# A change to a kernel

A Trainium2 kernel in Tile for eight cores. Each change is traced through the code before it is run; then its result is given, and at the end why.

## The inputs

From the reference program:

~~~python
kernel_name = 'mk_decoder_preln_d1_seqx_r4_de38f0'
~~~

The reference program's inputs, by name, type and shape, before any split over the cores:

~~~text
x: bfloat16 [2, 1024, 256]
ctx_768: bfloat16 [2, 64, 192]
L0_attn_Wq: bfloat16 [256, 256]
L0_attn_Wk: bfloat16 [256, 256]
L0_attn_Wv: bfloat16 [256, 256]
L0_attn_Wo: bfloat16 [256, 256]
L0_attn_W_down_kv: bfloat16 [256, 64]
L0_attn_W_up_k: bfloat16 [64, 256]
L0_attn_W_up_v: bfloat16 [64, 256]
L0_xattn_q_w: bfloat16 [256, 256]
L0_xattn_q_b: bfloat16 [256]
L0_xattn_kv_w: bfloat16 [192, 512]
L0_xattn_kv_b: bfloat16 [512]
L0_xattn_proj_w: bfloat16 [256, 256]
L0_xattn_proj_b: bfloat16 [256]
L0_ffn_Wr: bfloat16 [256, 16]
L0_ffn_Wg: bfloat16 [16, 256, 128]
L0_ffn_Wu: bfloat16 [16, 256, 128]
L0_ffn_Wd: bfloat16 [16, 128, 256]
L0_ffn_Sg: bfloat16 [256, 256]
L0_ffn_Su: bfloat16 [256, 256]
L0_ffn_Sd: bfloat16 [256, 256]
~~~

## The kernel

This version passes the check below.

~~~python
import ml_dtypes
import numpy as np
import concourse.bass as bass
from concourse import mybir
from concourse.libnrt import PhysicalAddress, get_dma_mask_from_physical, logical_to_physical_core_id
ACT = mybir.ActivationFunctionType
ALU = mybir.AluOpType
AX = mybir.AxisListType
F32 = mybir.dt.float32
BF = mybir.dt.bfloat16
F16 = mybir.dt.float16
U32 = mybir.dt.uint32
RATE = 0.01 * 0.01
SHIFT = 30.0
EPS = 1e-5
def input_shard_spec():
    return {"x": ("core_a", None, None), "ctx_768": ("core_a", None, None)}
def _tables():
    j = np.arange(1024, dtype=np.float64)
    f = np.zeros((4, 128, 1160), np.float64)
    for r in range(4):
        up = (j + 256 * r < 1024).astype(np.float64)
        up[:256] = 1.0
        plus = up * np.exp(-RATE * j)
        minus = (1 - up) * np.exp(RATE * (j - 1024))
        cols = np.r_[0:256, 392:1160]
        f[r, :64, cols] = plus[:, None]
        f[r, 64:, cols] = minus[:, None]
        f[r, 64:, 256:384] = np.exp(RATE * j[:128])
        f[r, :, 384:392] = (1.0 / (plus + minus)).reshape(8, 128).T
    i = np.arange(256, dtype=np.float64)
    sg = np.exp(RATE * np.stack([i, -i])) / 16.0
    g = np.repeat(sg, 64, axis=0)
    k = np.arange(128)
    small = np.zeros((128, 154))
    small[:, 0:128] = np.minimum(1.0, np.exp(2 * RATE * (k[:, None] - k[None, :])))
    small[k, 128 + k // 16] = 1
    small[k, 136 + k // 64] = 1
    small[:, 138:154] = np.arange(16)
    sel = np.zeros((128, 8, 2, 64))
    for h in range(16):
        sel[h, h // 2, h % 2, :] = -1
    f32 = lambda a, *s: np.ascontiguousarray(a.reshape(*s), dtype=np.float32)
    return (
        f32(f, 512, 1160),
        f32(g, 128, 256),
        f32(small, 128, 154),
        np.ascontiguousarray(sel.reshape(128, 1024)).astype(ml_dtypes.bfloat16),
        np.eye(128, dtype=np.float16),
        np.eye(128).astype(ml_dtypes.bfloat16),
    )
def kernel(tc, ins, outs):
    nc = tc.nc
    out = outs[0]
    V, S, G, T, SP = nc.vector, nc.scalar, nc.gpsimd, nc.tensor, nc.sync
    ftab, gtab, stab, selt, idt, idbt = [
        nc.inline_tensor(a, name=f"tab{n}") for n, a in enumerate(_tables())
    ]
    from contextlib import ExitStack
    with ExitStack() as es:
        cp = es.enter_context(tc.tile_pool(name="const", bufs=1))
        wp = es.enter_context(tc.tile_pool(name="work", bufs=2))
        fp = es.enter_context(tc.tile_pool(name="ffn", bufs=3))
        pp_ = es.enter_context(tc.tile_pool(name="probs", bufs=10))
        ps_o = es.enter_context(tc.tile_pool(name="ps_o", bufs=1, space=bass.MemoryType.PSUM))
        ps_m = es.enter_context(tc.tile_pool(name="ps_m", bufs=2, space=bass.MemoryType.PSUM))
        es_s = es.enter_context(ExitStack())
        ps_s = es_s.enter_context(tc.tile_pool(name="ps_s", bufs=2, space=bass.MemoryType.PSUM))
        def ctile(shape, dt, name):
            return cp.tile(shape, dt, name=name, tag=name)
        def mps(shape, dt=F32):
            return ps_m.tile(shape, dt, name="mps", tag="mps")
        x = ins["x"]
        pid = SP.partition_id()
        r4 = SP.snap(pid % 4)
        xr = [ctile([128, 2, 256], BF, f"xr{p}") for p in range(4)]
        def load_x(p):
            SP.dma_start(
                out=xr[p][:],
                in_=x[0, bass.ds(((r4 + p) % 4) * 256, 256), :].rearrange("(t p) d -> p t d", p=128),
            )
        def load(eng, shape, src, name, dt=BF):
            t = ctile(shape, dt, name)
            eng.dma_start(out=t[:], in_=src)
            return t
        wupk = ctile([128, 256], BF, "wupk")
        wupv = ctile([128, 256], BF, "wupv")
        fac = ctile([128, 1160], F32, "fac")
        mhalf = ctile([128, 2], F32, "mhalf")
        V.memset(mhalf[:], -0.5)
        ident = load(S, [128, 128], idt[:, :], "ident", F16)
        wk = load(S, [128, 2, 256], ins["L0_attn_Wk"].rearrange("(p j) n -> p j n", j=2), "wk")
        wv = load(S, [128, 2, 256], ins["L0_attn_Wv"].rearrange("(p j) n -> p j n", j=2), "wv")
        load_x(0)
        wd_ = load(G, [128, 2, 64], ins["L0_attn_W_down_kv"].rearrange("(m p) c -> p m c", p=128), "wdn")
        gt = load(G, [128, 256], gtab[:, :], "gt", F32)
        S.dma_start(out=wupk[0:64, :], in_=ins["L0_attn_W_up_k"][:, :])
        wq = load(SP, [128, 2, 256], ins["L0_attn_Wq"].rearrange("(p j) n -> p j n", j=2), "wq")
        small = load(S, [128, 154], stab[:, :], "small", F32)
        wact = ctile([128, 2], F32, "wact")
        S.activation(out=wact[:], in_=mhalf[:], func=ACT.Exp)
        mt, mk, mv_, iota = small[:, 0:128], small[:, 128:136], small[:, 136:138], small[:, 138:154]
        load_x(1)
        load_x(2)
        SP.dma_start(out=fac[:, 0:392], in_=ftab[bass.ds(r4 * 128, 128), 0:392])
        load_x(3)
        SP.dma_start(out=fac[:, 392:1160], in_=ftab[bass.ds(r4 * 128, 128), 392:1160])
        SP.dma_start(out=wupv[0:64, :], in_=ins["L0_attn_W_up_v"][:, :])
        SP.dma_start(out=wupv[64:128, :], in_=ins["L0_attn_W_up_v"][:, :])
        identb = load(SP, [128, 128], idbt[:, :], "identb", BF)
        ctx = load(SP, [64, 192], ins["ctx_768"][0], "ctx")
        kvw = ctile([128, 2, 512], BF, "kvw")
        SP.dma_start(out=kvw[:, 0, :], in_=ins["L0_xattn_kv_w"][0:128, :])
        SP.dma_start(out=kvw[0:64, 1, :], in_=ins["L0_xattn_kv_w"][128:192, :])
        brow = ctile([128, 4, 256], BF, "brow")
        wo = load(SP, [128, 2, 256], ins["L0_attn_Wo"].rearrange("(c p) n -> p c n", p=128), "wo")
        qw = load(SP, [128, 2, 256], ins["L0_xattn_q_w"].rearrange("(p j) n -> p j n", j=2), "qw")
        pw = load(SP, [128, 2, 256], ins["L0_xattn_proj_w"].rearrange("(c p) n -> p c n", p=128), "pw")
        sel = load(SP, [128, 8, 128], selt.rearrange("p (a b) -> p a b", a=8), "sel", BF)
        wr = load(SP, [128, 2, 16], ins["L0_ffn_Wr"].rearrange("(p j) e -> p j e", j=2), "wr")
        sgw = load(SP, [128, 2, 256], ins["L0_ffn_Sg"].rearrange("(p j) n -> p j n", j=2), "sgw")
        suw = load(SP, [128, 2, 256], ins["L0_ffn_Su"].rearrange("(p j) n -> p j n", j=2), "suw")
        sdw = load(SP, [128, 2, 256], ins["L0_ffn_Sd"].rearrange("(c p) n -> p c n", p=128), "sdw")
        wg, wu, wd = [], [], []
        for q in range(4):
            es4 = slice(4 * q, 4 * q + 4)
            wg.append(load(SP, [128, 4, 2, 128], ins["L0_ffn_Wg"][es4].rearrange("e (p j) n -> p e j n", j=2), f"wg{q}"))
            wu.append(load(SP, [128, 4, 2, 128], ins["L0_ffn_Wu"][es4].rearrange("e (p j) n -> p e j n", j=2), f"wu{q}"))
            wd.append(load(SP, [128, 4, 256], ins["L0_ffn_Wd"][es4].rearrange("e f n -> f e n"), f"wd{q}"))
        PEN = mybir.EngineType
        warm = ctile([128, 2], F32, "warm")
        V.memset(warm[:], 1.0)
        G.tensor_tensor(out=warm[:], in0=warm[:], in1=mhalf[:], op=ALU.pow)
        V.memset(wupk[64:128, :], 0.0)
        zer = ctile([128, 512], F16, "zer")
        V.memset(zer[:], 0.0)
        vaug = ctile([128, 8, 16, 17], F16, "vaug")
        V.memset(vaug[:, :, :, 16:17], 1.0)
        def ln_stats(srcs, name):
            n = len(srcs)
            fin = ln_front(srcs, name)
            return fin()
        def ln_front(srcs, name):
            n = len(srcs)
            st = wp.tile([128, n, 6], F32, name="st" + name, tag="st" + name)
            mv = wp.tile([128, n, 2], F32, name="mvv" + name, tag="mvv" + name)
            ve = wp.tile([128, n], F32, name="ve" + name, tag="ve" + name)
            rs = wp.tile([128, n], F32, name="rs" + name, tag="rs" + name)
            for i in range(n):
                V.bn_stats(out=st[:, i], in_=srcs[i])
            for i in range(n):
                V.bn_aggr(out=mv[:, i], in_=st[:, i])
            V.tensor_scalar(out=ve[:], in0=mv[:, :, 1], scalar1=EPS, scalar2=None, op0=ALU.add)
            def fin():
                G.tensor_tensor(out=rs[:], in0=ve[:], in1=mhalf[:, 0:n], op=ALU.pow)
                return [(mv[:, i, 0:1], rs[:, i : i + 1]) for i in range(n)]
            return fin
        def ln_apply(src, mean, rs, name, eng=V):
            xh = wp.tile([128, 256], F16, name="xh" + name, tag="xh" + name)
            eng.tensor_scalar(out=xh[:], in0=src, scalar1=mean, scalar2=rs, op0=ALU.subtract, op1=ALU.mult)
            return xh
        def ln_nb(mean, rs, name):
            nb = wp.tile([128, 1], F32, name="nb" + name, tag="nb" + name)
            V.tensor_scalar(out=nb[:], in0=mean, scalar1=rs, scalar2=-1.0, op0=ALU.mult, op1=ALU.mult)
            return nb
        def ln_apply_act(src, rs, nb, name):
            xh = wp.tile([128, 256], F16, name="xh" + name, tag="xh" + name)
            S.activation(out=xh[:], in_=src, func=ACT.Identity, bias=nb[:], scale=rs)
            return xh
        def ln_T(tp, xh):
            for j in range(2):
                T.transpose(tp[:, j, :], xh[:].rearrange("p (d j) -> p j d", j=2)[:, j, :], ident[:])
        def layernorm_T(src):
            ((mean, rs),) = ln_stats([src], "c")
            xh = ln_apply(src, mean, rs, "c")
            yield
            tp = mps([128, 2, 128], F16)
            ln_T(tp, xh)
            return tp
        xT = [ctile([128, 2, 256], F16, f"xT{p}") for p in range(4)]
        lat = [ctile([128, 256], F16, f"lat{p}") for p in range(4)]
        latb = ctile([128, 128], F16, "latb")
        qT = [ctile([128, 2, 128], F16, f"qT{t}") for t in range(2)]
        qa = [ctile([128, 16, 128], F16, f"qa{t}") for t in range(2)]
        bd = ctile([128, 2, 8, 2, 64], F16, "bd")
        wkvT = ctile([128, 2, 2, 128], F16, "wkvT")
        wkd = ctile([128, 2, 2, 64], F16, "wkd")
        def q_proj(t):
            qp = mps([128, 2, 128])
            for c in range(2):
                for j in range(2):
                    T.matmul(qp[:, c, :], wq[:, j, c * 128 : (c + 1) * 128], xT[0][:, j, t * 128 : (t + 1) * 128], start=(j == 0), stop=(j == 1))
            (V.tensor_copy if t else S.copy)(out=qT[t][:], in_=qp[:])
        def q_absorb(t, g):
            if t == 0 and g < 2:
                qp = ps_o.tile([128, 4, 128], F32, name=f"qp{g}", tag=f"o{g}")
            else:
                qp = mps([128, 4, 128])
            c = g // 2
            for hh in range(4):
                T.matmul(qp[:, hh, :], bd[:, c, 4 * (g % 2) + hh].rearrange("p a c -> p (a c)"), qT[t][:, c, :])
            V.tensor_tensor(out=qa[t][:, 4 * g : 4 * g + 4, :], in0=qp[:], in1=gt[:, t * 128 : (t + 1) * 128].unsqueeze(1).to_broadcast([128, 4, 128]), op=ALU.mult)
        def fcol(p):
            return 0 if p == 0 else 392 + (p - 1) * 256
        def lat_mm(p, cols, dup=False):
            lo, hi = cols
            lp = mps([128, hi - lo])
            for j in range(2):
                T.matmul(lp[:], wkd[:, j].rearrange("p a c -> p (a c)"), xT[p][:, j, lo:hi], start=(j == 0), stop=(j == 1))
            V.tensor_tensor(out=lat[p][:, lo:hi], in0=lp[:], in1=fac[:, fcol(p) + lo : fcol(p) + hi], op=ALU.mult)
            if dup:
                V.tensor_tensor(out=latb[:], in0=lp[:], in1=fac[:, 256:384], op=ALU.mult)
        def v_up(p):
            vp = mps([128, 2, 256])
            for t in range(2):
                T.matmul(vp[:, t, :], lat[p][:, t * 128 : t * 128 + 128], wupv[:])
            V.tensor_tensor(out=vaug[:, 2 * p : 2 * p + 2, :, 0:16], in0=vp[:].rearrange("p t (h d) -> p t h d", d=16), in1=fac[:, 384 + 2 * p : 386 + 2 * p].unsqueeze(2).unsqueeze(3).to_broadcast([128, 2, 16, 16]), op=ALU.mult)
        def dummy(n, rhs=None):
            rhs = zer[:] if rhs is None else rhs
            wt = ps_o.tile([128, 512], F32, name="wt", tag="o1")
            for _ in range(n):
                T.matmul(wt[:, 0 : rhs.shape[-1]], zer[:, 0:128], rhs)
        def prologue():
            dummy(5)
            tp = ps_s.tile([128, 2, 512], F32, name="s", tag="s")[:, 0].rearrange("p (m j d) -> p m j d", m=2, j=2)
            for m in range(2):
                for j in range(2):
                    T.matmul(tp[:, m, j, :], wk[:, j, m * 128 : (m + 1) * 128], ident[:], start=True, stop=False)
                    T.matmul(tp[:, m, j, :], wv[:, j, m * 128 : (m + 1) * 128], ident[:], start=False, stop=True)
            S.copy(out=wkvT[:], in_=tp)
            upT = mps([128, 2, 64])
            for c in range(2):
                T.matmul(upT[:, c, :], wupk[:, c * 128 : (c + 1) * 128], ident[:, 0:64])
            def mkbd(c):
                V.tensor_tensor(out=bd[:, c, :, 0, :], in0=upT[:, c, :].unsqueeze(1).to_broadcast([128, 8, 64]), in1=mk.unsqueeze(2).to_broadcast([128, 8, 64]), op=ALU.mult)
            def dupbd(c):
                V.tensor_copy(out=bd[:, c, :, 1, :], in_=bd[:, c, :, 0, :])
            dummy(1)
            wps = ps_s.tile([128, 2, 512], F32, name="s", tag="s")[:, 0, 0:128].rearrange("p (j c) -> p j c", j=2)
            for j in range(2):
                for m in range(2):
                    T.matmul(wps[:, j, :], wkvT[:, m, j, :], wd_[:, m, :], start=(m == 0), stop=(m == 1))
            S.copy(out=wkd[:], in_=wps.unsqueeze(2).to_broadcast([128, 2, 2, 64]))
            (s0,) = ln_stats([xr[0][:, 0, :]], "a0")
            (s1,) = ln_stats([xr[0][:, 1, :]], "a1")
            mkbd(0)
            xh0 = ln_apply(xr[0][:, 0, :], *s0, "a0")
            tp0 = mps([128, 2, 128], F16)
            ln_T(tp0, xh0)
            S.copy(out=xT[0][:, :, 0:128], in_=tp0[:])
            xh1 = ln_apply(xr[0][:, 1, :], *s1, "a1")
            tp1 = mps([128, 2, 128], F16)
            ln_T(tp1, xh1)
            dummy(2, xh1[:])
            dupbd(0)
            fin1 = ln_front([xr[1][:, 0, :], xr[1][:, 1, :]], "b1")
            b0, b1 = fin1()
            V.tensor_copy(out=xT[0][:, :, 128:256], in_=tp1[:])
            q_proj(0)
            mkbd(1)
            nbs = [ln_nb(*b, f"b1{i}") for i, b in enumerate((b0, b1))]
            xb = [ln_apply_act(xr[1][:, i, :], b[1], nbs[i], f"b1{i}") for i, b in enumerate((b0, b1))]
            q_absorb(0, 0)
            lat_mm(0, (128, 256))
            q_absorb(0, 1)
            tr(1, xb)
            dupbd(1)
        sts, xhs = {}, {}
        def st(p):
            sts[p] = ln_stats([xr[p][:, 0, :], xr[p][:, 1, :]], f"b{p}")
        def xh(p):
            xhs[p] = [ln_apply(xr[p][:, i, :], *sts[p][i], f"b{p}{i}", G if p == 3 else V) for i in range(2)]
        def tr(p, xhs):
            tp = mps([128, 2, 256], F16)
            for i in range(2):
                ln_T(tp[:, :, i * 128 : (i + 1) * 128], xhs[i])
            V.tensor_copy(out=xT[p][:], in_=tp[:])
        o_ps = {}
        def open_o(t):
            o = ps_o.tile([128, 16, 17], F32, name=f"o{t}", tag=f"o{t}")
            T.matmul(o[:].rearrange("p h d -> p (h d)"), zer[:, 0:128], zer[:, 0:272], start=True, stop=False, skip_group_check=True)
            o_ps[t] = o
        sd = [ctile([128, 16, 128], F32, f"sd{t}") for t in range(2)]
        def keys(t, kt):
            return latb[:] if (t == 1 and kt == 0) else lat[kt // 2][:, (kt % 2) * 128 : (kt % 2) * 128 + 128]
        def diag(t, g):
            ds = mps([128, 4, 128]) if t == 0 else ps_o.tile([128, 4, 128], F32, name="ds", tag="o0")
            T.matmul(ds[:].rearrange("p h q -> p (h q)"), keys(t, t), qa[t][:, 4 * g : 4 * g + 4, :].rearrange("p h q -> p (h q)"))
            V.tensor_tensor(out=sd[t][:, 4 * g : 4 * g + 4, :], in0=ds[:], in1=mt.unsqueeze(1).to_broadcast([128, 4, 128]), op=ALU.mult)
        def attn_p(t, kt, half):
            if kt == t:
                src = sd[t][:, 8 * half : 8 * half + 8, :].rearrange("p h q -> p (h q)")
            else:
                s = ps_s.tile([128, 2, 512], F32, name="s", tag="s")
                for gi in range(2):
                    g = 2 * half + gi
                    T.matmul(s[:, gi, :], keys(t, kt), qa[t][:, 4 * g : 4 * g + 4, :].rearrange("p h q -> p (h q)"))
                src = s[:].rearrange("p a n -> p (a n)")
            pr = pp_.tile([128, 8, 128], BF, name="pr", tag="pr")
            S.activation(out=pr[:].rearrange("p h q -> p (h q)"), in_=src, func=ACT.Exp, bias=-SHIFT)
            return pr
        def attn_o(t, kt, half, pr, last):
            for hh in range(8):
                h = half * 8 + hh
                T.matmul(o_ps[t][:, h, :], pr[:, hh, :], vaug[:, kt, h, :], start=False, stop=last, skip_group_check=True)
        def attn(t, kt, last):
            for half in range(2):
                attn_o(t, kt, half, attn_p(t, kt, half), last)
        def normalise(o, t, name):
            rl = wp.tile([128, 16], F32, name="rl", tag="rl")
            V.reciprocal(out=rl[:], in_=o[:, :, 16])
            on = wp.tile([128, 256], F16, name="on", tag="on")
            V.tensor_tensor(out=on[:].rearrange("p (h d) -> p h d", d=16), in0=o[:, :, 0:16], in1=rl[:].unsqueeze(2).to_broadcast([128, 16, 16]), op=ALU.mult)
            yield
            tp = mps([128, 2, 128], F16)
            for c in range(2):
                T.transpose(tp[:, c, :], on[:, c * 128 : (c + 1) * 128], ident[:])
            oT = wp.tile([128, 2, 128], F16, name="oT", tag="oT")
            V.tensor_copy(out=oT[:], in_=tp[:])
            yield
            return oT
        kbd = ctile([128, 2, 512], F16, "kbd")
        vbd = ctile([128, 8, 34], F16, "vbd")
        brow_ld = [(0, ins["L0_xattn_q_b"][:].unsqueeze(0)), (1, ins["L0_xattn_kv_b"][0:256].unsqueeze(0)), (2, ins["L0_xattn_kv_b"][256:512].unsqueeze(0)), (3, ins["L0_xattn_proj_b"][:].unsqueeze(0))]
        mpad = [ctile([128, 128], BF, f"mpad{t}") for t in range(2)]
        ones = ctile([128, 128], F16, "ones")
        cT = ctile([128, 2, 2, 64], BF, "cT")
        def more_consts():
            G.memset(kvw[64:128, 1, :], 0.0)
            G.memset(brow[:], 0.0)
            for i, src in brow_ld:
                SP.dma_start(out=brow[0:1, i, :], in_=src)
            G.memset(ones[:], 1.0)
            G.memset(cT[:], 0.0)
            for t in range(2):
                G.memset(mpad[t][:], 0.0)
        def cross_prep():
            ctp = mps([128, 2, 64], BF)
            T.transpose(ctp[:, 0, :], ctx[:, 0:128], identb[0:64, 0:64])
            T.transpose(ctp[0:64, 1, :], ctx[:, 128:192], identb[0:64, 0:64])
            V.tensor_copy(out=cT[:, 0, :, :], in_=ctp[:, 0, :].unsqueeze(1).to_broadcast([128, 2, 64]))
            V.tensor_copy(out=cT[0:64, 1, :, :], in_=ctp[0:64, 1, :].unsqueeze(1).to_broadcast([64, 2, 64]))
            yield
            for gg in range(2):
                kp = mps([128, 64])
                for c in range(2):
                    T.matmul(kp[:], kvw[:, c, gg * 128 : (gg + 1) * 128], cT[:, c, 0, :], start=(c == 0), stop=False)
                T.matmul(kp[:], brow[:, 1, gg * 128 : (gg + 1) * 128], ones[:, 0:64], start=False, stop=True)
                V.tensor_tensor(out=kbd[:, gg].rearrange("p (h k) -> p h k", k=64), in0=kp[:].unsqueeze(1).to_broadcast([128, 8, 64]), in1=mk.unsqueeze(2).to_broadcast([128, 8, 64]), op=ALU.mult)
            yield
            vp = mps([128, 256])
            for c in range(2):
                T.matmul(vp[:], cT[:, c].rearrange("p a k -> p (a k)"), kvw[:, c, 256:512], start=(c == 0), stop=False)
            T.matmul(vp[:], ones[:], brow[:, 2, :], start=False, stop=True)
            v5 = vbd[:].rearrange("p a (b d) -> p a b d", d=17)
            for b in range(2):
                V.tensor_scalar(out=v5[:, :, b, 0:16], in0=vp[:].rearrange("p (a b d) -> p a b d", b=2, d=16)[:, :, b, :], scalar1=mv_[:, b : b + 1], scalar2=None, op0=ALU.mult)
                V.tensor_copy(out=v5[:, :, b, 16:17], in_=mv_[:, b : b + 1].unsqueeze(1).to_broadcast([128, 8, 1]))
        x2 = [ctile([128, 256], F32, f"x2_{t}") for t in range(2)]
        xT3 = [ctile([128, 2, 128], F16, f"xT3_{t}") for t in range(2)]
        cw = [ctile([128, 16], F16, f"cw{t}") for t in range(2)]
        def chain(t):
            oT = yield from normalise(o_ps[t], t, "a")
            ap = mps([128, 256])
            for c in range(2):
                T.matmul(ap[:], oT[:, c, :], wo[:, c, :], start=(c == 0), stop=(c == 1))
            x1 = wp.tile([128, 256], F32, name="x1", tag="x1")
            V.tensor_tensor(out=x1[:], in0=ap[:], in1=xr[0][:, t, :], op=ALU.add)
            tp = yield from layernorm_T(x1[:])
            x2T = wp.tile([128, 2, 128], F16, name="x2T", tag="x2T")
            V.tensor_copy(out=x2T[:], in_=tp[:])
            yield
            qp = mps([128, 2, 128])
            for gg in range(2):
                for j in range(2):
                    T.matmul(qp[:, gg, :], qw[:, j, gg * 128 : (gg + 1) * 128], x2T[:, j, :], start=(j == 0), stop=False)
                T.matmul(qp[:, gg, :], brow[:, 0, gg * 128 : (gg + 1) * 128], ones[:], start=False, stop=True)
            q2 = wp.tile([128, 2, 128], F16, name="q2", tag="q2")
            V.tensor_scalar(out=q2[:], in0=qp[:], scalar1=0.25, scalar2=None, op0=ALU.mult)
            yield
            for gg in range(2):
                sn = mps([128, 8, 64])
                T.matmul(sn[:].rearrange("p h k -> p (h k)"), q2[:, gg, :], kbd[:, gg, :])
                V.tensor_reduce(out=mpad[t][:, gg * 8 : gg * 8 + 8], in_=sn[:], axis=AX.X, op=ALU.max)
            yield
            mtp = mps([128, 128], BF)
            T.transpose(mtp[:], mpad[t][:], identb[:])
            mT = wp.tile([128, 128], BF, name="mT", tag="mT")
            V.tensor_copy(out=mT[:], in_=mtp[:])
            yield
            p2 = wp.tile([128, 8, 128], BF, name="p2", tag="p2")
            for gg in range(2):
                st = mps([128, 4, 128])
                for a in range(4):
                    T.matmul(st[:, a, :], kbd[:, gg, a * 128 : (a + 1) * 128], q2[:, gg, :], start=True, stop=False)
                    T.matmul(st[:, a, :], sel[:, gg * 4 + a, :], mT[:], start=False, stop=True)
                S.activation(out=p2[:, gg * 4 : gg * 4 + 4, :], in_=st[:], func=ACT.Exp)
                yield
            o2 = mps([128, 16, 17])
            for a in range(8):
                T.matmul(o2[:, 2 * a : 2 * a + 2, :].rearrange("p h d -> p (h d)"), p2[:, a, :], vbd[:, a, :])
            oT2 = yield from normalise(o2, t, "b")
            pp = mps([128, 256])
            for c in range(2):
                T.matmul(pp[:], oT2[:, c, :], pw[:, c, :], start=(c == 0), stop=False)
            T.matmul(pp[:], ones[:], brow[:, 3, :], start=False, stop=True)
            V.tensor_tensor(out=x2[t][:], in0=pp[:], in1=x1[:], op=ALU.add)
            yield
            tp = yield from layernorm_T(x2[t][:])
            V.tensor_copy(out=xT3[t][:], in_=tp[:])
            yield
            rp = mps([128, 16])
            for j in range(2):
                T.matmul(rp[:], xT3[t][:, j, :], wr[:, j, :], start=(j == 0), stop=(j == 1))
            lg = wp.tile([128, 16], F32, name="lg", tag="lg")
            V.tensor_copy(out=lg[:], in_=rp[:])
            m8 = wp.tile([128, 8], F32, name="m8", tag="m8")
            V.max(out=m8[:], in_=lg[:])
            i8 = wp.tile([128, 8], U32, name="i8", tag="i8")
            V.max_index(out=i8[:], in_max=m8[:], in_values=lg[:])
            i8f = wp.tile([128, 2], F32, name="i8f", tag="i8f")
            V.tensor_copy(out=i8f[:], in_=i8[:, 0:2])
            nm = wp.tile([128, 1], F32, name="nm", tag="nm")
            V.tensor_scalar(out=nm[:], in0=m8[:, 0:1], scalar1=-1.0, scalar2=None, op0=ALU.mult)
            ex = wp.tile([128, 16], F32, name="ex", tag="ex")
            sm = wp.tile([128, 1], F32, name="sm", tag="sm")
            S.activation(out=ex[:], in_=lg[:], func=ACT.Exp, bias=nm[:], accum_out=sm[:])
            rsm = wp.tile([128, 1], F32, name="rsm", tag="rsm")
            V.reciprocal(out=rsm[:], in_=sm[:])
            s0 = wp.tile([128, 16], F32, name="s0", tag="s0")
            V.tensor_scalar(out=s0[:], in0=iota, scalar1=i8f[:, 0:1], scalar2=None, op0=ALU.is_equal)
            s1 = wp.tile([128, 16], F32, name="s1", tag="s1")
            V.scalar_tensor_tensor(out=s1[:], in0=iota, scalar=i8f[:, 1:2], in1=s0[:], op0=ALU.is_equal, op1=ALU.add)
            V.scalar_tensor_tensor(out=cw[t][:], in0=ex[:], scalar=rsm[:], in1=s1[:], op0=ALU.mult, op1=ALU.mult)
            yield
        ot = [ctile([128, 256], BF, f"ot{t}") for t in range(2)]
        cbs = [ctile([128, 16, 128], F16, f"cbs{t}") for t in range(2)]
        def cbcast(t, ps_g):
            for grp in range(4):
                cb = ps_g.tile([128, 4, 128], F32, name="gu", tag="gu")
                for e in range(4):
                    T.matmul(cb[:, e, :], cw[t][:, grp * 4 + e : grp * 4 + e + 1].to_broadcast([128, 128]), ident[:])
                (V.tensor_copy if t and grp % 2 else S.copy)(out=cbs[t][:, 4 * grp : 4 * grp + 4, :], in_=cb[:])
                yield
        def ffn(t, ps_g):
            y = ps_o.tile([128, 256], F32, name=f"y{t}", tag=f"o{t}")
            units = [(grp * 4, 4) for grp in range(4)] + [(None, 2)]
            pend = []
            nu = 0
            def down():
                nonlocal nu
                e0, n, h2 = pend.pop(0)
                for e in range(n):
                    rhs = sdw[:, e, :] if e0 is None else wd[e0 // 4][:, e, :]
                    T.matmul(y[:], h2[:, e, :], rhs, start=(nu == 0), stop=(nu == 17))
                    nu += 1
            for e0, n in units:
                def proj(wa, sa):
                    dst = ps_g.tile([128, n, 128], F32, name="gu", tag="gu")
                    for e in range(n):
                        for j in range(2):
                            lhs = sa[:, j, e * 128 : (e + 1) * 128] if e0 is None else wa[e0 // 4][:, e, j, :]
                            T.matmul(dst[:, e, :], lhs, xT3[t][:, j, :], start=(j == 0), stop=(j == 1))
                    return dst
                def ft(name, dt=BF):
                    return fp.tile([128, n, 128], dt, name=f"{name}{t}", tag=f"{name}{t}")
                gp = proj(wg, sgw)
                th, h1, us, h2 = ft("th", F16), ft("h1"), ft("us"), ft("h2")
                S.activation(out=th[:], in_=gp[:], func=ACT.Tanh, scale=0.5)
                V.scalar_tensor_tensor(out=h1[:], in0=th[:], scalar=1.0, in1=gp[:], op0=ALU.add, op1=ALU.mult)
                yield
                up = proj(wu, suw)
                S.activation(out=us[:], in_=up[:], func=ACT.Copy, scale=0.5)
                if e0 is not None:
                    uc = ft("uc")
                    if t:
                        V.tensor_tensor(out=uc[:], in0=us[:], in1=cbs[t][:, e0 : e0 + n, :], op=ALU.mult)
                    else:
                        for i in (0, 2):
                            G.tensor_tensor(out=uc[:, i : i + 2], in0=us[:, i : i + 2], in1=cbs[t][:, e0 + i : e0 + i + 2, :], op=ALU.mult)
                    us = uc
                V.tensor_tensor(out=h2[:], in0=h1[:], in1=us[:], op=ALU.mult)
                yield
                pend.append((e0, n, h2))
                if len(pend) > 2:
                    down()
                    yield
            while pend:
                down()
            V.tensor_tensor(out=ot[t][:], in0=y[:], in1=x2[t][:], op=ALU.add)
        every = [ctile([128, 8, 256], BF, f"every{t}") for t in range(2)]
        ov = out.rearrange("b (r t p) d -> p t (b r) d", t=2, p=128)
        def send(cc, t):
            S.dma_start(out=ov[:, t, 0, :], in_=ot[t][:])
            recv = cc.sems[t]
            for arm in tc.SwitchCoreId([mybir.EngineType.Pool, mybir.EngineType.SP], n=512):
                me = arm.logical % 8
                if me == 0:
                    cc.wait_entry_barrier(synchronizes=[every[t][:]])
                    inc = 0
                    for r in range(1, 8):
                        ph = logical_to_physical_core_id(arm.logical + r, arm.node_id_4, trn_type="TRN2")
                        inc += bin(get_dma_mask_from_physical(ph, int(arm) % 128)).count("1")
                    cc.wait_inc(recv, inc, acquire=[every[t][:]])
                    SP.dma_start(out=ov[:, t, 1:8, :], in_=every[t][:, 1:8, :])
                else:
                    ph = logical_to_physical_core_id(arm.logical - me, arm.node_id_4, trn_type="TRN2")
                    pa = PhysicalAddress.from_phys(ph, node_id=arm.node_id_4)
                    cc.remote_dma(
                        every[t][:, me, :], ot[t][:], remote_sem=recv, pid=pa.pnc, routing_id=pa.rid,
                        dma_engine_mask=get_dma_mask_from_physical(int(arm) % 128, ph),
                    )
        with tc.collective(replica_groups=[list(range(8))], shared_outs=[e[:] for e in every], sems=2) as cc:
            def run(*gens):
                gens = list(gens)
                while gens:
                    for g in list(gens):
                        if next(g, g) is g:
                            gens.remove(g)
            a_steps = [(1, 0), (2, 0), (3, 0), (1, 1), (2, 1), (3, 1), (4, 0), (5, 0), (4, 1), (5, 1), (6, 0), (0, 0), (7, 0), (6, 1), (0, 1), (7, 1)]
            b_steps = [(0, 0), (2, 0), (3, 0), (4, 0), (5, 0), (6, 0), (0, 1), (2, 1), (3, 1), (4, 1), (5, 1), (6, 1), (7, 0), (7, 1), (1, 0), (1, 1)]
            L = lambda f, *a, **k: (lambda: f(*a, **k))
            hooks = {
                0: [L(lat_mm, 1, (0, 256)), L(q_absorb, 0, 2), L(st, 2)],
                1: [L(open_o, 0), L(q_absorb, 0, 3), L(st, 3), L(xh, 2)],
                2: [lambda: tr(2, xhs[2]), L(lat_mm, 0, (0, 128), dup=True), L(xh, 3)],
                3: [L(lat_mm, 2, (0, 256)), L(v_up, 0)],
                4: [L(v_up, 1), L(q_proj, 1), more_consts],
                5: [L(q_absorb, 1, 0), L(v_up, 2)],
                6: [lambda: tr(3, xhs[3]), L(q_absorb, 1, 1), L(open_o, 1)],
                7: [L(lat_mm, 3, (0, 256)), L(diag, 0, 0)],
                8: [L(v_up, 3), L(diag, 0, 1)],
                9: [L(diag, 0, 2)],
                10: [L(diag, 0, 3)],
                11: [L(q_absorb, 1, 2)],
                12: [L(q_absorb, 1, 3)],
            }
            pend = []
            left = {0: 16, 1: 16}
            def flush():
                t, kt, h, pr = pend.pop(0)
                left[t] -= 1
                attn_o(t, kt, h, pr, left[t] < 2)
            with tc.manual_schedule(engines={PEN.DVE, PEN.Activation, PEN.Pool}):
                prologue()
                for i, (kt, h) in enumerate(a_steps):
                    pend.append((0, kt, h, attn_p(0, kt, h)))
                    for f in hooks.get(i, []):
                        f()
                    if len(pend) > 4:
                        flush()
                while pend:
                    flush()
            run(cross_prep())
            run(chain(0))
            for i, (kt, h) in enumerate(b_steps):
                pend.append((1, kt, h, attn_p(1, kt, h)))
                if 9 <= i < 13:
                    diag(1, i - 9)
                if len(pend) > 2:
                    flush()
            while pend:
                flush()
            es_s.close()
            ps_g = es.enter_context(tc.tile_pool(name="ps_g", bufs=4, space=bass.MemoryType.PSUM))
            run(chain(1))
            run(cbcast(0, ps_g))
            run(ffn(0, ps_g))
            run(cbcast(1, ps_g))
            run(ffn(1, ps_g))
            send(cc, 0)
            send(cc, 1)
~~~

## The check

Each version is built for the chip and then run in the instruction-level simulator with its race detector on. The run must end, and the outputs must be finite and agree with the reference within bounds. A version can fail by a data race, a semaphore race, a deadlock, NaN or inf, wrong values, a read of memory that it has not written, or a refusal by the build. The simulator fills memory that was never written with NaN and refuses most reads of bytes that still belong to an earlier tile. Tile gives a tile its slot at its first write; tiles of one tag take their slots in the order in which the code first writes them, while other ready work may be reordered; a deadlock over slots is found when the kernel is built.

## Change 1, to the kernel above

~~~diff
--- before.py
+++ after.py
@@ -37,15 +37,15 @@
     small[k, 128 + k // 16] = 1
     small[k, 136 + k // 64] = 1
     small[:, 138:154] = np.arange(16)
-    sel = np.zeros((128, 8, 2, 64))
-    for h in range(16):
+    sel = np.zeros((128, 4, 2, 64))
+    for h in range(8):
         sel[h, h // 2, h % 2, :] = -1
     f32 = lambda a, *s: np.ascontiguousarray(a.reshape(*s), dtype=np.float32)
     return (
         f32(f, 512, 1160),
         f32(g, 128, 256),
         f32(small, 128, 154),
-        np.ascontiguousarray(sel.reshape(128, 1024)).astype(ml_dtypes.bfloat16),
+        np.ascontiguousarray(sel.reshape(128, 512)).astype(ml_dtypes.bfloat16),
         np.eye(128, dtype=np.float16),
         np.eye(128).astype(ml_dtypes.bfloat16),
     )
@@ -116,7 +116,7 @@
         wo = load(SP, [128, 2, 256], ins["L0_attn_Wo"].rearrange("(c p) n -> p c n", p=128), "wo")
         qw = load(SP, [128, 2, 256], ins["L0_xattn_q_w"].rearrange("(p j) n -> p j n", j=2), "qw")
         pw = load(SP, [128, 2, 256], ins["L0_xattn_proj_w"].rearrange("(c p) n -> p c n", p=128), "pw")
-        sel = load(SP, [128, 8, 128], selt.rearrange("p (a b) -> p a b", a=8), "sel", BF)
+        sel = load(SP, [128, 4, 128], selt.rearrange("p (a b) -> p a b", a=4), "sel", BF)
         wr = load(SP, [128, 2, 16], ins["L0_ffn_Wr"].rearrange("(p j) e -> p j e", j=2), "wr")
         sgw = load(SP, [128, 2, 256], ins["L0_ffn_Sg"].rearrange("(p j) n -> p j n", j=2), "sgw")
         suw = load(SP, [128, 2, 256], ins["L0_ffn_Su"].rearrange("(p j) n -> p j n", j=2), "suw")
@@ -321,79 +321,122 @@
             return oT
         kbd = ctile([128, 2, 512], F16, "kbd")
         vbd = ctile([128, 8, 34], F16, "vbd")
-        brow_ld = [(0, ins["L0_xattn_q_b"][:].unsqueeze(0)), (1, ins["L0_xattn_kv_b"][0:256].unsqueeze(0)), (2, ins["L0_xattn_kv_b"][256:512].unsqueeze(0)), (3, ins["L0_xattn_proj_b"][:].unsqueeze(0))]
-        mpad = [ctile([128, 128], BF, f"mpad{t}") for t in range(2)]
+        brow_ld = [(0, ins["L0_xattn_kv_b"][0:256]), (1, ins["L0_xattn_kv_b"][256:512]), (2, ins["L0_xattn_proj_b"][:])]
+        mph = [[ctile([128, 128], BF, f"mph{t}{g}") for g in range(2)] for t in range(2)]
         ones = ctile([128, 128], F16, "ones")
+        ident4 = ctile([128, 128], F16, "ident4")
         cT = ctile([128, 2, 2, 64], BF, "cT")
+        qbpad = ctile([128, 2, 128], BF, "qbpad")
+        kbrow = ctile([128, 2, 512], F16, "kbrow")
+        qwc = ctile([128, 2, 256], F16, "qwc")
         def more_consts():
             G.memset(kvw[64:128, 1, :], 0.0)
             G.memset(brow[:], 0.0)
+            G.memset(qbpad[:], 0.0)
             for i, src in brow_ld:
-                SP.dma_start(out=brow[0:1, i, :], in_=src)
+                SP.dma_start(out=brow[0:1, i, :], in_=src.unsqueeze(0))
+            for g in range(2):
+                SP.dma_start(out=qbpad[:, g, 0:1], in_=ins["L0_xattn_q_b"][g * 128 : (g + 1) * 128].unsqueeze(1))
             G.memset(ones[:], 1.0)
             G.memset(cT[:], 0.0)
+            G.tensor_scalar(out=ident4[:], in0=ident[:], scalar1=0.25, scalar2=None, op0=ALU.mult)
             for t in range(2):
-                G.memset(mpad[t][:], 0.0)
+                for g in range(2):
+                    G.memset(mph[t][g][:], 0.0)
         def cross_prep():
             ctp = mps([128, 2, 64], BF)
             T.transpose(ctp[:, 0, :], ctx[:, 0:128], identb[0:64, 0:64])
             T.transpose(ctp[0:64, 1, :], ctx[:, 128:192], identb[0:64, 0:64])
             V.tensor_copy(out=cT[:, 0, :, :], in_=ctp[:, 0, :].unsqueeze(1).to_broadcast([128, 2, 64]))
             V.tensor_copy(out=cT[0:64, 1, :, :], in_=ctp[0:64, 1, :].unsqueeze(1).to_broadcast([64, 2, 64]))
-            yield
             for gg in range(2):
                 kp = mps([128, 64])
                 for c in range(2):
                     T.matmul(kp[:], kvw[:, c, gg * 128 : (gg + 1) * 128], cT[:, c, 0, :], start=(c == 0), stop=False)
-                T.matmul(kp[:], brow[:, 1, gg * 128 : (gg + 1) * 128], ones[:, 0:64], start=False, stop=True)
+                T.matmul(kp[:], brow[:, 0, gg * 128 : (gg + 1) * 128], ones[:, 0:64], start=False, stop=True)
                 V.tensor_tensor(out=kbd[:, gg].rearrange("p (h k) -> p h k", k=64), in0=kp[:].unsqueeze(1).to_broadcast([128, 8, 64]), in1=mk.unsqueeze(2).to_broadcast([128, 8, 64]), op=ALU.mult)
-            yield
+            wm = mps([128, 256])
+            for j in range(2):
+                T.matmul(wm[:], ones[:], qw[:, j, :], start=(j == 0), stop=(j == 1))
+            for j in range(2):
+                V.scalar_tensor_tensor(out=qwc[:, j, :], in0=wm[:], scalar=-1.0 / 256, in1=qw[:, j, :], op0=ALU.mult, op1=ALU.add)
             vp = mps([128, 256])
             for c in range(2):
                 T.matmul(vp[:], cT[:, c].rearrange("p a k -> p (a k)"), kvw[:, c, 256:512], start=(c == 0), stop=False)
-            T.matmul(vp[:], ones[:], brow[:, 2, :], start=False, stop=True)
+            T.matmul(vp[:], ones[:], brow[:, 1, :], start=False, stop=True)
             v5 = vbd[:].rearrange("p a (b d) -> p a b d", d=17)
             for b in range(2):
                 V.tensor_scalar(out=v5[:, :, b, 0:16], in0=vp[:].rearrange("p (a b d) -> p a b d", b=2, d=16)[:, :, b, :], scalar1=mv_[:, b : b + 1], scalar2=None, op0=ALU.mult)
                 V.tensor_copy(out=v5[:, :, b, 16:17], in_=mv_[:, b : b + 1].unsqueeze(1).to_broadcast([128, 8, 1]))
-        x2 = [ctile([128, 256], F32, f"x2_{t}") for t in range(2)]
+            for gg in range(2):
+                kb = mps([128, 512])
+                T.matmul(kb[:], qbpad[:, gg, :], kbd[:, gg, :])
+                V.tensor_scalar(out=kbrow[:, gg, :], in0=kb[:], scalar1=0.25, scalar2=None, op0=ALU.mult)
+            yield
+        x2 = [ctile([128, 256], F16, f"x2_{t}") for t in range(2)]
         xT3 = [ctile([128, 2, 128], F16, f"xT3_{t}") for t in range(2)]
         cw = [ctile([128, 16], F16, f"cw{t}") for t in range(2)]
-        def chain(t):
+        def chain(t, ps_g=None):
             oT = yield from normalise(o_ps[t], t, "a")
             ap = mps([128, 256])
             for c in range(2):
                 T.matmul(ap[:], oT[:, c, :], wo[:, c, :], start=(c == 0), stop=(c == 1))
-            x1 = wp.tile([128, 256], F32, name="x1", tag="x1")
+            x1 = wp.tile([128, 256], F16, name="x1", tag="x1")
             V.tensor_tensor(out=x1[:], in0=ap[:], in1=xr[0][:, t, :], op=ALU.add)
-            tp = yield from layernorm_T(x1[:])
-            x2T = wp.tile([128, 2, 128], F16, name="x2T", tag="x2T")
-            V.tensor_copy(out=x2T[:], in_=tp[:])
-            yield
+            tp = mps([128, 2, 128], F16)
+            ln_T(tp, x1)
+            x1T = wp.tile([128, 2, 128], F16, name="x1T", tag="x1T")
+            S.copy(out=x1T[:], in_=tp[:]) if t else V.tensor_copy(out=x1T[:], in_=tp[:])
+            st_ = wp.tile([128, 6], F32, name="st1", tag="st1")
+            mv1 = wp.tile([128, 2], F32, name="mv1", tag="mv1")
+            rs16 = wp.tile([128, 1], F16, name="rs16", tag="rs16")
+            V.bn_stats(out=st_[:], in_=x1[:])
+            V.bn_aggr(out=mv1[:], in_=st_[:])
+            ve1 = wp.tile([128, 1], F32, name="ve1", tag="ve1")
+            V.tensor_scalar(out=ve1[:], in0=mv1[:, 1:2], scalar1=EPS, scalar2=None, op0=ALU.add)
+            G.tensor_tensor(out=rs16[:], in0=ve1[:], in1=mhalf[:, 0:1], op=ALU.pow)
+            yield
+            def snt():
+                return ps_g.tile([128, 8, 64], F32, name="gu", tag="gu") if t else mps([128, 8, 64])
+            def kbias(sn, gg):
+                T.matmul(sn[:].rearrange("p h k -> p (h k)"), ones[:], kbrow[:, gg, :], start=True, stop=False)
+            sns = []
+            if t:
+                for gg in range(2):
+                    sns.append(snt())
+                    kbias(sns[gg], gg)
             qp = mps([128, 2, 128])
             for gg in range(2):
                 for j in range(2):
-                    T.matmul(qp[:, gg, :], qw[:, j, gg * 128 : (gg + 1) * 128], x2T[:, j, :], start=(j == 0), stop=False)
-                T.matmul(qp[:, gg, :], brow[:, 0, gg * 128 : (gg + 1) * 128], ones[:], start=False, stop=True)
+                    T.matmul(qp[:, gg, :], qwc[:, j, gg * 128 : (gg + 1) * 128], x1T[:, j, :], start=(j == 0), stop=(j == 1))
+            rb = mps([128, 128])
+            T.matmul(rb[:], rs16[:].to_broadcast([128, 128]), ident4[:])
             q2 = wp.tile([128, 2, 128], F16, name="q2", tag="q2")
-            V.tensor_scalar(out=q2[:], in0=qp[:], scalar1=0.25, scalar2=None, op0=ALU.mult)
+            V.tensor_tensor(out=q2[:], in0=qp[:], in1=rb[:].unsqueeze(1).to_broadcast([128, 2, 128]), op=ALU.mult)
             yield
             for gg in range(2):
-                sn = mps([128, 8, 64])
-                T.matmul(sn[:].rearrange("p h k -> p (h k)"), q2[:, gg, :], kbd[:, gg, :])
-                V.tensor_reduce(out=mpad[t][:, gg * 8 : gg * 8 + 8], in_=sn[:], axis=AX.X, op=ALU.max)
-            yield
-            mtp = mps([128, 128], BF)
-            T.transpose(mtp[:], mpad[t][:], identb[:])
-            mT = wp.tile([128, 128], BF, name="mT", tag="mT")
-            V.tensor_copy(out=mT[:], in_=mtp[:])
-            yield
+                if not t:
+                    sns.append(snt())
+                    kbias(sns[gg], gg)
+                T.matmul(sns[gg][:].rearrange("p h k -> p (h k)"), q2[:, gg, :], kbd[:, gg, :], start=False, stop=True)
+            def stm(gg):
+                st = (ps_o.tile([128, 4, 128], F32, name="st", tag="o1") if gg == 0 else mps([128, 4, 128])) if t else mps([128, 4, 128])
+                for a in range(4):
+                    T.matmul(st[:, a, :], kbrow[:, gg, a * 128 : (a + 1) * 128], ones[:], start=True, stop=False)
+                    T.matmul(st[:, a, :], kbd[:, gg, a * 128 : (a + 1) * 128], q2[:, gg, :], start=False, stop=False)
+                return st
+            sts_ = [stm(gg) for gg in range(2)] if t else []
+            for gg in range(2):
+                V.tensor_reduce(out=mph[t][gg][:, 0:8], in_=sns[gg][:], axis=AX.X, op=ALU.max)
             p2 = wp.tile([128, 8, 128], BF, name="p2", tag="p2")
             for gg in range(2):
-                st = mps([128, 4, 128])
+                mtp = mps([128, 128], BF)
+                T.transpose(mtp[:], mph[t][gg][:], identb[:])
+                mT = wp.tile([128, 128], BF, name="mT", tag="mT")
+                S.copy(out=mT[:], in_=mtp[:]) if t else V.tensor_copy(out=mT[:], in_=mtp[:])
+                st = sts_[gg] if t else stm(gg)
                 for a in range(4):
-                    T.matmul(st[:, a, :], kbd[:, gg, a * 128 : (a + 1) * 128], q2[:, gg, :], start=True, stop=False)
-                    T.matmul(st[:, a, :], sel[:, gg * 4 + a, :], mT[:], start=False, stop=True)
+                    T.matmul(st[:, a, :], sel[:, a, :], mT[:], start=False, stop=True)
                 S.activation(out=p2[:, gg * 4 : gg * 4 + 4, :], in_=st[:], func=ACT.Exp)
                 yield
             o2 = mps([128, 16, 17])
@@ -401,15 +444,16 @@
                 T.matmul(o2[:, 2 * a : 2 * a + 2, :].rearrange("p h d -> p (h d)"), p2[:, a, :], vbd[:, a, :])
             oT2 = yield from normalise(o2, t, "b")
             pp = mps([128, 256])
+            T.matmul(pp[:], ones[:], brow[:, 2, :], start=True, stop=False)
             for c in range(2):
-                T.matmul(pp[:], oT2[:, c, :], pw[:, c, :], start=(c == 0), stop=False)
-            T.matmul(pp[:], ones[:], brow[:, 3, :], start=False, stop=True)
+                T.matmul(pp[:], oT2[:, c, :], pw[:, c, :], start=False, stop=(c == 1))
             V.tensor_tensor(out=x2[t][:], in0=pp[:], in1=x1[:], op=ALU.add)
             yield
             tp = yield from layernorm_T(x2[t][:])
             V.tensor_copy(out=xT3[t][:], in_=tp[:])
             yield
-            rp = mps([128, 16])
+        def router(t, ps_g):
+            rp = mps([128, 16]) if t else ps_g.tile([128, 16], F32, name="gu", tag="gu")
             for j in range(2):
                 T.matmul(rp[:], xT3[t][:, j, :], wr[:, j, :], start=(j == 0), stop=(j == 1))
             lg = wp.tile([128, 16], F32, name="lg", tag="lg")
@@ -432,12 +476,11 @@
             s1 = wp.tile([128, 16], F32, name="s1", tag="s1")
             V.scalar_tensor_tensor(out=s1[:], in0=iota, scalar=i8f[:, 1:2], in1=s0[:], op0=ALU.is_equal, op1=ALU.add)
             V.scalar_tensor_tensor(out=cw[t][:], in0=ex[:], scalar=rsm[:], in1=s1[:], op0=ALU.mult, op1=ALU.mult)
-            yield
         ot = [ctile([128, 256], BF, f"ot{t}") for t in range(2)]
         cbs = [ctile([128, 16, 128], F16, f"cbs{t}") for t in range(2)]
         def cbcast(t, ps_g):
             for grp in range(4):
-                cb = ps_g.tile([128, 4, 128], F32, name="gu", tag="gu")
+                cb = mps([128, 4, 128]) if t else ps_g.tile([128, 4, 128], F32, name="gu", tag="gu")
                 for e in range(4):
                     T.matmul(cb[:, e, :], cw[t][:, grp * 4 + e : grp * 4 + e + 1].to_broadcast([128, 128]), ident[:])
                 (V.tensor_copy if t and grp % 2 else S.copy)(out=cbs[t][:, 4 * grp : 4 * grp + 4, :], in_=cb[:])
@@ -563,10 +606,14 @@
                 flush()
             es_s.close()
             ps_g = es.enter_context(tc.tile_pool(name="ps_g", bufs=4, space=bass.MemoryType.PSUM))
-            run(chain(1))
+            run(chain(1, ps_g))
+            router(0, ps_g)
             run(cbcast(0, ps_g))
             run(ffn(0, ps_g))
+            router(1, ps_g)
+            f1 = ffn(1, ps_g)
+            next(f1)
             run(cbcast(1, ps_g))
-            run(ffn(1, ps_g))
+            run(f1)
             send(cc, 0)
             send(cc, 1)
~~~

### Trace

1. The diff, hunk by hunk.
   - `_tables`: `sel` shrinks to 4 pairs, 8 heads, 512 columns.
   - The `sel` load becomes `[128, 4, 128]`.
   - Constants: `brow_ld` has three rows. `mpad` becomes four `mph` tiles. `ident4`, `qbpad`, `kbrow` and `qwc` are new.
   - `cross_prep`: `brow` indices shift, and column centring (`wm`, `qwc`) and bias rows (`kb`, `kbrow`) are added.
   - `chain`: `x1` and `x2` become F16, and the raw `x1` is transposed. `rs16`, `rb` and a new `q2` appear. Score tiles move to `gu` (t=1), `o1` and `mps`. `stm` splits the score groups, and the `pp` bias goes first.
   - `router` leaves `chain`; `cbcast(1)` uses `mps`.
   - The tail passes `ps_g`, calls `router`, and takes one `ffn(1)` step before `cbcast(1)`.

2. `sel`. Before, `sel[:, gg*4+a]` picked row 8*gg+2*a+b of a transposed 16-column max. Now each `mph[t][gg]` holds its 8 maxima in columns 0..7. After the transpose these are rows 0..7, and `sel[h, h//2, h%2, :] = -1` picks row 2a+b. The 512 columns match `a=4`. This closes.

3. Bias rows. `brow_ld` puts the kv halves at 0 and 1 and the projection bias at 2; the uses are `brow[:, 0]`, `brow[:, 1]` and `brow[:, 2]`, so they agree. `qbpad` is cleared by `G.memset(qbpad[:], 0.0)` and column 0 is then filled by DMA, which Tile orders as an overlapping write. `kb = qbpad.T @ kbd` has only row 0 nonzero, and all 128 rows of `kbrow` are written. `ones.T @ kbrow` therefore gives the bias score on every query row, and `kbrow.T @ ones` gives it transposed. The factor 0.25 matches `ident4`.

4. Centring. `wm` holds the column sums of `qw` over both j and all 128 partitions, and `qwc = qw - wm/256`. Then x1 @ qwc = x1 @ qw - mean(x1) * colsum(qw), which is the mean subtraction of the layer norm. `ln_T(tp, x1)` gives row p, plane j as feature 2p+j, matching `"(p j) n -> p j n"`. The algebra holds.

5. `rb`. `rs16[:].to_broadcast([128,128])` as stationary against `ident4` gives rb[m, n] = 0.25*rs16[n]. `ident4` is written by GpSimd in `more_consts` at hook 4, before its use. GpSimd reads SBUF only here, so that operand is legal.

6. The consumer: `V.tensor_tensor(out=q2[:], in0=qp[:], in1=rb[:].unsqueeze(1)...)`. Is either input in SBUF? `qp = mps(...)` and `rb = mps([128, 128])` are both PSUM. The Trainium skill's PSUM page says a VectorE instruction may take at most one tensor input from PSUM, and that with two, the second reads as zeros with no error. On the chip, q2 would be zero. Whether the build refuses it or the simulator models the zeros is not in the printed lines, so this is a fault of uncertain form.

7. Slots. `mps` has two banks. In chain(0), `qp` and `rb` hold both until q2 reads them. Then sn0 and sn1 hold both until the two reductions, after which mtp0, st0, mtp1 and st1 follow. With st0 in one bank, mtp1 takes the bank mtp0 left after its copy. In chain(1), sns use two of the four `gu` banks, st0 uses `o1` after `o_ps[1]` was read by `normalise`, and st1 keeps one `mps` bank while mtp0 and mtp1 take turns in the other. Slots come from free ones, so no cycle appears. `st` on `o1` is 2 KiB, one bank.

8. `sns` accumulation. `kbias` opens the whole 512-column bank with `start=True, stop=False`. The q2 matmul over the same 512 columns adds with `start=False, stop=True`. Each sn has its own bank, so nothing clears the bits between the two. This is sound.

9. `stm`. The four groups a=0..3 share one 2 KiB bank, 128 columns each:
   `T.matmul(st[:, a, :], kbrow..., start=True, stop=False)` and `T.matmul(st[:, a, :], kbd..., start=False, stop=False)`.
   The closing matmul has moved to a later loop: `T.matmul(st[:, a, :], sel[:, a, :], mT[:], start=False, stop=True)`. Do the written bits of a=0 survive until then?

10. By hand, for all 128 partitions.
    - a=0: start clears the bank's bits, writes columns 0..127 and sets their bits; kbd adds.
    - a=1: start clears the bits of the entire bank, columns 0..127 included, then sets 128..255.
    - a=2: clears again and sets 256..383.
    - a=3: clears again and sets 384..511.
    Afterwards only columns 384..511 have bits set. The data of a=0..2 remains, with bits clear.
    The second loop runs `sel` with start=False. At a=0 the bits are clear, so it overwrites: st = -max, and the score is lost. The same happens at a=1 and a=2. At a=3 it adds correctly.

11. Does the old order have this? No. It closed `sel` for each a before the next a's start, so every sum was finished when its bits were cleared. The new split leaves groups open across starts, the very case the PSUM page names as wrong numbers with no error. TensorE matmuls complete in program order, so no schedule rescues this within one tile. It occurs for t=0, where `stm(gg)` is called just before the loop, and for t=1 through `sts_`.

12. Effect. `p2 = exp(-max)` is the same for all 64 keys of a head, in three pairs of every four. The ones column in `vbd` normalises this to a uniform average of values, for 12 of 16 heads. The result is finite unless exp(-max) overflows, or underflows to zero for all keys of a head. Cross-attention output is then wrong, `x2` shifts, and the router's top two may flip.

13. The only matmuls passing `skip_group_check=True` are in `open_o` and `attn_o`. The `stm` calls do not pass it, so a check on open groups may act at a=1. How and when it acts is not printed.

14. Remaining places. `pp` starts with the bias over all 256 columns and then adds; sound. `router` has no yield left inside and writes `cw[t]` before `cbcast(t)`. `next(f1)` runs ffn(1) through its first h1; `cbs[1]` is first read in the later `run(f1)`, after `cbcast(1)` wrote it. `mph` is fully zeroed before the transpose. `send` is unchanged.

15. Weighing. Two faults lie in the cross-attention. The two-PSUM-input multiply in step 6 may be refused by the build or give zeros. The bit clearing in step 10 is certain on every schedule, and the simulator follows the written bits. The likeliest forecast is finite, wrong outputs; a build refusal, for the operands, is the runner-up.

Verdict before the run: it gives wrong values (chance of passing: 6 in 100).

### Result

The version was refused by the build.

~~~text
AssertionError: tensor_tensor: in0 and in1 cannot both be in PSUM; an instruction reads at most one non-scalar input from PSUM (copy one to SBUF first)
~~~

## Trying a fix

Step 6 found it: the refused `tensor_tensor` has `in0=qp[:]` and `in1=rb[:]`, both from `mps`. `rb` must go through SBUF. Step 10's cleared bits in `stm` would surface next, so each `a` must close its `sel` sum before the next start.

~~~diff
--- before.py
+++ after.py
@@ -413,5 +413,7 @@
             T.matmul(rb[:], rs16[:].to_broadcast([128, 128]), ident4[:])
             q2 = wp.tile([128, 2, 128], F16, name="q2", tag="q2")
-            V.tensor_tensor(out=q2[:], in0=qp[:], in1=rb[:].unsqueeze(1).to_broadcast([128, 2, 128]), op=ALU.mult)
+            rbs = wp.tile([128, 128], F32, name="rbs", tag="rbs")
+            V.tensor_copy(out=rbs[:], in_=rb[:])
+            V.tensor_tensor(out=q2[:], in0=qp[:], in1=rbs[:].unsqueeze(1).to_broadcast([128, 2, 128]), op=ALU.mult)
             yield
             for gg in range(2):
@@ -420,11 +422,11 @@
                     kbias(sns[gg], gg)
                 T.matmul(sns[gg][:].rearrange("p h k -> p (h k)"), q2[:, gg, :], kbd[:, gg, :], start=False, stop=True)
-            def stm(gg):
+            def stm(gg, mT):
                 st = (ps_o.tile([128, 4, 128], F32, name="st", tag="o1") if gg == 0 else mps([128, 4, 128])) if t else mps([128, 4, 128])
                 for a in range(4):
                     T.matmul(st[:, a, :], kbrow[:, gg, a * 128 : (a + 1) * 128], ones[:], start=True, stop=False)
                     T.matmul(st[:, a, :], kbd[:, gg, a * 128 : (a + 1) * 128], q2[:, gg, :], start=False, stop=False)
+                    T.matmul(st[:, a, :], sel[:, a, :], mT[:], start=False, stop=True)
                 return st
-            sts_ = [stm(gg) for gg in range(2)] if t else []
             for gg in range(2):
                 V.tensor_reduce(out=mph[t][gg][:, 0:8], in_=sns[gg][:], axis=AX.X, op=ALU.max)
@@ -435,7 +437,5 @@
                 mT = wp.tile([128, 128], BF, name="mT", tag="mT")
                 S.copy(out=mT[:], in_=mtp[:]) if t else V.tensor_copy(out=mT[:], in_=mtp[:])
-                st = sts_[gg] if t else stm(gg)
-                for a in range(4):
-                    T.matmul(st[:, a, :], sel[:, a, :], mT[:], start=False, stop=True)
+                st = stm(gg, mT)
                 S.activation(out=p2[:, gg * 4 : gg * 4 + 4, :], in_=st[:], func=ACT.Exp)
                 yield
~~~

The multiply now reads one PSUM tile and `rbs` in SBUF, at 512 bytes per partition in each of two slots. Each `st` sum closes before the next start clears the bank, as in the passing kernel. Score tiles are first written after `mT`, so `mps` never has more claimants than before. The remaining risks are a later build refusal hidden by this one and the F16 `x1`, `x2` and `rs16`, whose rounding could flip a router choice. Chance of passing: 80 in 100.

The patched version passed the check.

The run confirms that the build accepts the patched version and that its outputs are within bounds; it was not run on a chip. The patch cures the refusal, and `rb` still scales the scores. It gives up, for t=1, issuing the `kbrow` and `kbd` matmuls before the maxima. Copying `qp` instead of `rb` would also do. "each `a` must close its `sel` sum" is too strong: one start per bank, with no later one, would keep the bits. The `stm` hunks were not run alone, so their need is not proven.

## Why change 1 failed

The deciding rule is the limit of one non-scalar PSUM input, which the Trainium skill's PSUM page also gives for VectorE. `rb` is no `[P, 1]` scalar but a full 128-column operand. Before the change, `qp` was scaled by a constant with `tensor_scalar`, so the line had one PSUM input.

The second fault is read from the code and was not run alone: a start clears the written bits of the whole bank on the quadrants written, so a sum left open there is overwritten by its next matmul.

On a chip. The build refuses this version, so no program exists and nothing reaches a chip.

The trace in hindsight. Step 6 found the deciding line and rule. Its remark that the form of the fault "is not in the printed lines" was true. The false parts are the forecast in step 15 and the verdict, which ranked wrong values above a build refusal. The check lists a refusal by the build among the failures, and a refusal precedes every simulated value. An operand pair that breaks a stated limit of the engine should therefore have been ranked first.

The second fault, steps 9 to 11, was never reached, so its wrong values were not seen in a run. The group check raised in step 13 stays untested on the open groups.

To carry over. When a change gives a VectorE instruction a new tensor input, look up the pool of each of its tensor inputs. At most one non-scalar input may be in PSUM. The build refused a `tensor_tensor` with two, and a refusal ranks ahead of any fault in values.
